# A change to a kernel

A Trainium2 kernel in raw Bass for eight cores. Each change is traced through the code before it is run; then its result is given, and at the end why.

## The inputs

From the reference program:

~~~python
kernel_name = 'mk_sandwich_d1_jaxref_1024_6b09c0'
def setup_inputs(seed: int = 0):
    np.random.seed(seed)
    _w = jnp.asarray
    def _L0_attn_setup():
        import jax, jax.numpy as jnp
        import numpy as np
        import math
        DIM_EMB = 1024
        KSQRT = math.sqrt(DIM_EMB)
        key = jax.random.key(seed)
        ks = jax.random.split(key, 7)
        b, t, e, d = (4, 4096, DIM_EMB, 1024)
        s = 1.0 / math.sqrt(e)
        return {'x': jax.random.normal(ks[0], (b, t, e), dtype=jnp.float32), 'Wq': jax.random.normal(ks[1], (d, e), dtype=jnp.float32) * s, 'bq': jax.random.normal(ks[2], (d,), dtype=jnp.float32) * s, 'Wk': jax.random.normal(ks[3], (d, e), dtype=jnp.float32) * s, 'bk': jax.random.normal(ks[4], (d,), dtype=jnp.float32) * s, 'Wv': jax.random.normal(ks[5], (d, e), dtype=jnp.float32) * s, 'bv': jax.random.normal(ks[6], (d,), dtype=jnp.float32) * s}
    _L0_attn_in = _L0_attn_setup()
    def _L0_ffn_setup():
        import jax, jax.numpy as jnp
        import numpy as np
        QB = 127.0
        EPS = 1e-05
        def _ste(x, q):
            return x + jax.lax.stop_gradient(q - x)
        def bitlinear(x, W, b):
            w_scale = jnp.clip(jnp.mean(jnp.abs(W)), EPS, None)
            Wq = _ste(W, jnp.clip(jnp.round(W / w_scale), -1.0, 1.0) * w_scale)
            x_scale = jnp.clip(jnp.max(jnp.abs(x), axis=-1, keepdims=True), EPS, None)
            xq = _ste(x, jnp.clip(jnp.round(x * (QB / x_scale)), -QB - 1.0, QB) * (x_scale / QB))
            return jnp.einsum('bnd,hd->bnh', xq, Wq) + b
        key = jax.random.key(seed)
        k0, k1, k2 = jax.random.split(key, 3)
        B, N, D = (8, 4096, 1024)
        H = int(D * 4.0)
        x = jax.random.normal(k0, (B, N, D), dtype=jnp.float32)
        W1 = jax.random.normal(k1, (H, D), dtype=jnp.float32) * 0.02
        b1 = jnp.zeros((H,), dtype=jnp.float32)
        W2 = jax.random.normal(k2, (D, H), dtype=jnp.float32) * 0.02
        b2 = jnp.zeros((D,), dtype=jnp.float32)
        return {'x': x, 'W1': W1, 'b1': b1, 'W2': W2, 'b2': b2}
    _L0_ffn_in = _L0_ffn_setup()
    _d = {
        "L0_attn_x": _L0_attn_in["x"],
        "L0_attn_Wq": _L0_attn_in["Wq"],
        "L0_attn_bq": _L0_attn_in["bq"],
        "L0_attn_Wk": _L0_attn_in["Wk"],
        "L0_attn_bk": _L0_attn_in["bk"],
        "L0_attn_Wv": _L0_attn_in["Wv"],
        "L0_attn_bv": _L0_attn_in["bv"],
        "L0_ffn_W1": _L0_ffn_in["W1"],
        "L0_ffn_b1": _L0_ffn_in["b1"],
        "L0_ffn_W2": _L0_ffn_in["W2"],
        "L0_ffn_b2": _L0_ffn_in["b2"],
    }
    _x0 = _d["L0_attn_x"]
    _d["L0_attn_x"] = jax.random.normal(jax.random.fold_in(jax.random.key(seed), 1), (1, 16384, 1024), dtype=_x0.dtype)
    del _x0
    return _d
~~~

## The kernel

This version passes the check below. Parts that the changes do not touch are left out, as marked.

~~~python
import numpy as np
from contextlib import ExitStack
import concourse.bass as bass
import concourse.mybir as mybir
from concourse.bass_utils import run_bass_kernel_spmd
F32 = mybir.dt.float32
F16 = mybir.dt.float16
BF16 = mybir.dt.bfloat16
F8 = mybir.dt.float8e4
AF = mybir.ActivationFunctionType
ALU = mybir.AluOpType
AX = mybir.AxisListType.X
P = 128
E = 1024
H = 4096
S_TOT = 16384
NCORES = 8
QOWN = S_TOT // NCORES
EC = E // P
HC = H // P
NT_OWN = QOWN // P
NT_ALL = S_TOT // P
NB = 2 * (S_TOT // E)
NU = 4 * NB
EPS = 1e-5
QB = 127.0
ROUND = 1536.0
KIB = 1024
A11, A12, A21, A22, S1, S2, S4 = 0, 4, 8, 12, 16, 20, 24
S3 = A21
LO, HI, T1, T2, T3 = 0, 8, 16, 20, 24
VRING = 20
FIRST_ABS, FIRST_TERN = 70, 97
def pieces(first, u):
    k = u - first
    if k < 0:
        return range(0)
    return range(min(64, k * 5 // 2), min(64, (k + 1) * 5 // 2))
def own(n):
    return 8 * (n // 8) + (n % 8) // 2 + 4 * (n % 2)
def build_program():
    nc = bass.Bass("TRN2", target_bir_lowering=False)
    x_in = nc.dram_tensor("x_in", [S_TOT, E], F32, kind="ExternalInput").ap()
    wq_in = nc.dram_tensor("wq_in", [E, E], F32, kind="ExternalInput").ap()
    wk_in = nc.dram_tensor("wk_in", [E, E], F32, kind="ExternalInput").ap()
    wvt = nc.dram_tensor("wvt", [E, E], F32, kind="ExternalInput").ap()
    w1t = nc.dram_tensor("w1t", [E, H], F32, kind="ExternalInput").ap()
    w2t = nc.dram_tensor("w2t", [H, E], F32, kind="ExternalInput").ap()
    bq_in = nc.dram_tensor("bq_in", [E], F32, kind="ExternalInput").ap()
    bk_in = nc.dram_tensor("bk_in", [E], F32, kind="ExternalInput").ap()
    bv_in = nc.dram_tensor("bv_in", [E], F32, kind="ExternalInput").ap()
    b1_in = nc.dram_tensor("b1_in", [H], F32, kind="ExternalInput").ap()
    b2_in = nc.dram_tensor("b2_in", [E], F32, kind="ExternalInput").ap()
    y_out = nc.dram_tensor("y_out", [QOWN, E], F32, kind="ExternalOutput").ap()
    xn_scr = nc.dram_tensor("xn_scr", [NT_ALL, P, E], F16, kind="Internal").ap()
    k_scr = nc.dram_tensor("k_scr", [64, P, 28, P], F16, kind="Internal").ap()
    gq_scr = nc.dram_tensor("gq_scr", [P, 4, 16, P], F16, kind="Internal").ap()
    zn_scr = nc.dram_tensor("zn_scr", [NT_OWN, P, E], F16, kind="Internal").ap()
    w1_scr = nc.dram_tensor("w1_scr", [EC, P, H], F8, kind="Internal").ap()
    w2_scr = nc.dram_tensor("w2_scr", [HC, P, E], F8, kind="Internal").ap()
    with ExitStack() as ctx:
        probe = nc.alloc_sbuf_tensor("base_probe", [P, 8], F32)
        SB_BASE = None
        for a_ in nc.m.functions[0].allocations:
            try:
                if a_.memorylocations[0].name == "base_probe":
                    SB_BASE = int(a_.memorylocations[0].addr)
# ... lines 68 to 70 left out
        SB_LIMIT = SB_BASE + 212832
        cursor = [(SB_BASE + 64 + 63) // 64 * 64]
        def region(nbytes):
            off = cursor[0]
            cursor[0] = off + (nbytes + 31) // 32 * 32
            assert cursor[0] <= SB_LIMIT, (cursor[0], SB_LIMIT)
            return off
        def at(name, shape, dtype, off):
            return nc.alloc_sbuf_tensor_at(name, list(shape), dtype,
                                           offset=off).ap()
        R_K = [0, 0]
        R_K[0] = region(28 * KIB)
        R_G = region(4 * KIB)
        R_X = region(16 * KIB)
        R_K[1] = region(28 * KIB)
        R_Q = region(28 * KIB)
        R_Z = region(32 * KIB)
        R_V = region(40 * KIB)
        R_C = region(8 * KIB)
        R_U = region(6 * KIB)
        R_P = region(4 * KIB)
        R_PT = region(4 * KIB)
        R_N = region(2 * KIB)
        kb = [at(f"kb{i}", [P, 4, 28, P], F16, R_K[i]) for i in range(2)]
        xst = [at(f"xst{i}", [P, 2, E], F32, R_X + 8 * KIB * i)
               for i in range(2)]
        xst += [at(f"xst{i + 2}", [P, 2, E], F32, R_K[1] + 8 * KIB * i)
                for i in range(2)]
        qa = at("qa", [P, 4, 28, P], F16, R_Q)
        z_acc = at("z_acc", [P, 8, E], F32, R_Z)
        vb = at("vb", [P, VRING, E], F16, R_V)
        cb = [at(f"cb{i}", [P, E], F32, R_C + 4 * KIB * i) for i in range(2)]
        p1s = at("p1s", [P, 512], F32, R_U)
        u2 = at("u2", [P, 512], F32, R_U + 2 * KIB)
        wb = at("wb", [P, 512], F32, R_U + 4 * KIB)
        pb = [at(f"pb{i}", [P, E], F16, R_P + 2 * KIB * i) for i in range(2)]
        pt = [at(f"pt{i}", [P, EC, P], F16, R_PT + 2 * KIB * i)
              for i in range(2)]
        wst = [at(f"wst{i}", [P, E], F32, R_X + (4 + 4 * i) * KIB)
               for i in range(3)]
        w16 = [at(f"w16{i}", [P, E], F16, o) for i, o in enumerate(
            (R_G, R_G + 2 * KIB, R_V + 38 * KIB))]
        w8 = [at(f"w8{i}", [P, E], F8, R_V + (32 + i) * KIB) for i in range(2)]
        zn = [[at(f"zn0{i}", [P, E], F16, R_X + 2 * KIB * i)
               for i in range(2)],
              [at("zn10", [P, E], F16, R_V + 38 * KIB),
               at("zn11", [P, E], F16, R_N)]]
        wq_f = at("wq_f", [P, EC, E], F32, R_K[1] + 16 * KIB)
        wk_f = [at(f"wk_f{i}", [P, 2, E], F32, o) for i, o in enumerate(
            (R_Q + 20 * KIB, R_K[0] + 16 * KIB, R_P, R_V + 24 * KIB))]
        wq_b = at("wq_b", [P, EC, E], BF16, R_Z)
        wk_b = at("wk_b", [P, EC, E], BF16, R_Z + 16 * KIB)
        m_lo = at("m_lo", [P, 4, E], BF16, R_V + 32 * KIB)
# ... lines 124 to 141 left out
        b2 = at("b2", [P, E], F32, R_V + 24 * KIB)
        xr = [at("xr0", [P, E], F32, R_U), at("xr1", [P, E], F32, R_V + 28 * KIB)]
        zt = [at("zt0", [P, EC, P], F16, R_U + 4 * KIB),
              at("zt1", [P, EC, P], F16, R_V + 36 * KIB)]
        xq = [at(f"xq{i}", [P, E], F16, R_P + 2 * KIB * i) for i in range(2)]
        xqt = [at(f"xqt{i}", [P, EC, P], F16, R_PT + 2 * KIB * i)
               for i in range(2)]
        hf = at("hf", [P, H], F32, R_Z)
        hq = at("hq", [P, H], F16, R_Z + 16 * KIB)
        hqt = at("hqt", [P, HC, P], F16, R_Z + 24 * KIB)
        def cols(name, shape):
            n = int(np.prod(shape))
            return at(name, [P] + list(shape), F32, region(4 * n))
        ones_f = cols("ones_f", [P])
        mhalf = cols("mhalf", [2])
        half = cols("half", [1])
        minus1 = cols("minus1", [2])
        c_round = cols("c_round", [1])
        c_unround = cols("c_unround", [1])
        ident = at("ident", [P, P], F16, region(2 * P))
        bqc = cols("bqc", [EC])
        bqb = at("bqb", [P, EC], BF16, region(2 * EC))
        bcol = cols("bcol", [EC])
        bqs = cols("bqs", [EC])
        bsq = cols("bsq", [EC])
        fsq = cols("fsq", [16])
        ftot = cols("ftot", [2])
# ... lines 169 to 205 left out
        s2 = cols("s2", [4])
        ps_a = ExitStack()
        X = [ps_a.enter_context(nc.psum_tensor(f"X{i}", [P, 512], F32))
             for i in range(4)]
        Z = [ps_a.enter_context(nc.psum_tensor(f"Z{i}", [P, 512], F32))
             for i in range(3)]
        tb = ps_a.enter_context(nc.psum_tensor("tb", [P, EC, P], F16))
        ps_a.close()
        ps_b = ExitStack()
        mb = [ps_b.enter_context(nc.psum_tensor(f"mb{i}", [P, 512], F32))
              for i in range(8)]
        ps_b.close()
        ps_c = ExitStack()
        gb = [ps_c.enter_context(nc.psum_tensor(f"gb{i}", [P, 512], F32))
              for i in range(4)]
        ts = [ps_c.enter_context(nc.psum_tensor(f"ts{i}", [P, EC, P], F16))
              for i in range(4)]
        ps_c.close()
        ps_d = ExitStack()
        pj = ps_d.enter_context(nc.psum_tensor("pj", [P, E], F32))
        dn = ps_d.enter_context(nc.psum_tensor("dn", [P, E], F32))
        up = [ps_d.enter_context(nc.psum_tensor(f"up{i}", [P, 512], F32))
              for i in range(3)]
        ps_d.close()
        def sem(name):
            return ctx.enter_context(nc.semaphore(name))
        g_self = sem("g_self")
        g_bq = sem("g_bq")
        g_id = sem("g_id")
        bqc_ld = sem("bqc_ld")
        wq_ld = [sem(f"wq_ld{i}") for i in range(4)]
# ... lines 237 to 250 left out
        kc_d = sem("kc_d")
        kc_a = sem("kc_a")
# ... lines 253 to 280 left out
        t_mm = sem("t_mm")
        a_tb = sem("a_tb")
# ... lines 283 to 325 left out
        def prod(u, k):
            return 7 * u + (1, 6, 5, 7, 2, 3, 4).index(k) + 1
        def landed(n, ring):
            return 16 * (n // ring + 1)
        def w_src(w):
            if w < 32:
                c, q = w // 4, w % 4
                return w1t[c * P:(c + 1) * P, q * E:(q + 1) * E]
            return w2t[(w - 32) * P:(w - 31) * P, :]
        def w_dst(w):
            if w < 32:
                c, q = w // 4, w % 4
                return w1_scr[c][:, q * E:(q + 1) * E]
            return w2_scr[w - 32]
        x_t = x_in.rearrange("(t p) e -> t p e", p=P)
        def rescaled(u):
            return max(0, u - 3) if u < 64 else 60 + max(0, u - 67)
        def vslot(bb, kt):
            if bb < 16:
                return (2 * (4 * bb + kt % 4) + kt // 4) % VRING
            return 8 * ((bb + 1) % 2) + kt
        def x_buf(p):
            if p in (2, 3):
                return p, 16
            return p % 2, 16 if p < 2 else 16 * (p // 2)
        order = []
        for u in range(NU):
# ... lines 353 to 358 left out
        for t in range(NT_OWN + 1):
# ... lines 360 to 362 left out
                order += [("x", t + 1)]
            if t + 3 < NT_OWN:
                order += [("z", t + 3)]
        turn = {what: n for n, what in enumerate(order)}
        def pair(p):
            return 8 * (p // 4 % 16) + p % 4, 8 * (p // 4 % 16) + p % 4 + 4
        def m_rows(e_):
            return m_lo[:, e_, :] if e_ < 4 else m_hi[:, e_ - 4, :]
        with nc.Block() as block:
            @block.gpsimd
            def _(g):
                g.memset(ones_f[:], 1.0).then_inc(g_self, 1)
                g.memset(mhalf[:], -0.5).then_inc(g_self, 1)
                g.memset(half[:], 0.5).then_inc(g_self, 1)
                g.memset(minus1[:], -1.0).then_inc(g_self, 1)
                g.memset(c_round[:], ROUND).then_inc(g_self, 1)
                g.memset(c_unround[:], -ROUND).then_inc(g_self, 1)
                g.memset(ident[:], 0.0).then_inc(g_id, 1)
                for c in range(EC):
                    g.dma_start(out=bqc[:, c:c + 1],
                                in_=bq_in[c * P:(c + 1) * P].rearrange(
                                    "(p o) -> p o", o=1)).then_inc(bqc_ld, 16)
                g.wait_ge(g_self, 6)
                g.wait_ge(bqc_ld, 16 * EC)
                g.tensor_scalar(out=bqb[:], in0=bqc[:], scalar1=1.0,
                                scalar2=0.0, op0=ALU.mult, op1=ALU.add
                                ).then_inc(g_bq, 1)
                g.wait_ge(g_id, 1)
                g.affine_select(out=ident[:], in_=ident[:],
                                compare_op=ALU.not_equal, fill=1.0, base=0,
                                pattern=[[-1, P]], channel_multiplier=1
                                ).then_inc(g_id, 1)
                n_g = [6]
                def done(ins):
                    ins.then_inc(g_self, 1)
                    n_g[0] += 1
                    g.wait_ge(g_self, n_g[0])
# ... lines 400 to 435 left out
                def key_sums(p):
                    k = kb[p // 4 % 2][:, p % 4]
                    if p < 8:
                        g.wait_ge(kc_d, p + 1)
                        g.wait_ge(kc_a, p + 1)
                    else:
                        g.wait_ge(a_tb, turn["k", p, 1] + 1)
                    g.tensor_tensor(out=k[:, T1:T1 + 4, :],
                                    in0=k[:, HI:HI + 4, :],
# ... lines 445 to 453 left out
                def last_key_sum(p):
                    k = kb[p // 4 % 2][:, p % 4]
                    g.tensor_tensor(out=k[:, HI:HI + 4, :],
                                    in0=k[:, LO + 4:LO + 8, :],
                                    in1=k[:, T2:T2 + 4, :], op=ALU.subtract
                                    ).then_inc(t_ok, 1)
# ... lines 460 to 479 left out
                def weight_load(n):
                    if n < 3:
                        g.wait_ge(a_xs, NT_ALL)
                    elif n < 67:
                        g.wait_ge(a_ab, n - 2)
                    else:
                        g.wait_ge(a_rw, n - 66)
                    g.dma_start(out=wst[n % 3][:], in_=w_src(n % 64)
                                ).then_inc(wl_ld[n % 3], 16)
# ... lines 489 to 512 left out
                def max_step(u):
                    bb, pr = u // 4, u % 4
                    if bb % 16 == 0:
                        return
                    g.wait_ge(d_nb, u + 1)
                    if rescaled(u) > 1:
                        g.wait_ge(a_al, rescaled(u) - 1)
                    g.tensor_tensor(out=dnb[:], in0=nbm[:, bb % 2, pr, :],
                                    in1=nbm[:, (bb + 1) % 2, pr, :],
                                    op=ALU.subtract).then_inc(g_dn, 1)
# ... lines 523 to 587 left out
                def add_x(t):
                    g.wait_ge(a_n2, t + 1)
                    g.wait_ge(xr_ld[t % 2], landed(t, 2))
                    if t >= 5:
                        g.wait_ge(y_st[t % 5], landed(t - 5, 5))
                    g.tensor_tensor(out=x2[t % 5][:], in0=zb[t % 2][:],
                                    in1=xr[t % 2][:], op=ALU.add
                                    ).then_inc(g_x2, 1)
                def add_y(t):
                    g.wait_ge(a_on, t + 1)
                    g.tensor_tensor(out=x2[t % 5][:], in0=ob[t % 2][:],
                                    in1=x2[t % 5][:], op=ALU.add
                                    ).then_inc(g_y, 1)
# ... lines 601 to 617 left out
            def _(s):
                def load_x(p):
                    i, _ = x_buf(p)
                    if p in (4, 5):
                        s.wait_ge(a_xs, 2 * (p - 4) + 2)
                    elif p > 5:
                        s.wait_ge(a_xs, 2 * (p - 2) + 2)
                    t = pair(p)[0]
                    s.dma_start(
                        out=xst[i][:],
                        in_=x_t[t:t + 5:4].rearrange("t p e -> p t e")
                    ).then_inc(x_ld[i], 16)
                def store_xn(p):
                    lo, t = 2 * p % VRING, pair(p)[0]
                    s.wait_ge(a_xs, 2 * p + 2)
                    s.dma_start(
                        out=xn_scr[t:t + 5:4].rearrange("t p e -> p t e"),
                        in_=vb[:, lo:lo + 2, :]).then_inc(xn_st[p % 4], 16)
                def store_k(p):
                    s.wait_ge(t_ok, p + 1)
                    s.dma_start(out=k_scr[p], in_=kb[p // 4 % 2][:, p % 4]
                                ).then_inc(k_st[p % 8], 16)
                def load_k(p):
                    bb = p // 4
                    s.wait_ge(k_st[p % 8], 16 * ((p - 64) // 8 + 1))
                    s.wait_ge(prod_mm, prod(4 * bb - 5, 4))
                    s.dma_start(out=kb[bb % 2][:, p % 4], in_=k_scr[p - 64]
                                ).then_inc(k_ld[bb % 2], 16)
                def load_v(bb):
                    b = bb - 16
                    for i in range(4):
                        s.wait_ge(xn_st[i], 16 * (b + 1))
                    s.wait_ge(pv, 16 * (bb - 1))
                    for h in range(2):
                        t0 = 8 * b + 4 * h
                        s.dma_start(
                            out=vb[:, vslot(bb, 4 * h):vslot(bb, 4 * h) + 4, :],
                            in_=xn_scr[t0:t0 + 4].rearrange("t p e -> p t e")
                        ).then_inc(v_ld[bb % 2], 16)
                def store_q(n):
                    if n % 2 == 0:
                        s.wait_ge(gt_d, n // 2 + 1)
                    else:
                        s.wait_ge(gt_a, n // 2 + 1)
                    s.dma_start(out=gq_scr[:, :, n % 16, :],
                                in_=gst[:, n % 8]
                                ).then_inc(gq_st[n % 8], 16)
                def store_zn(u, i):
                    k = 4 * (u // 64) + u % 4
                    s.wait_ge(d_zn[i], k + 1)
                    s.dma_start(out=zn_scr[2 * k + i], in_=zn[u // 64][i][:]
                                ).then_inc(zn_st[i], 16)
                def load_zl(t):
                    s.wait_ge(zn_st[t % 2], 16 * (t // 2 + 1))
                    if t >= 2:
                        s.wait_ge(t_mm, turn["z", t - 2] + 1)
                    else:
                        s.wait_ge(pv, 4 * 124)
                    s.dma_start(out=zl[t % 2][:], in_=zn_scr[t]
                                ).then_inc(zl_ld[t % 2], 16)
# ... lines 678 to 759 left out
                def load_xr(t):
                    s.wait_ge(g_x2, t - 1)
                    s.dma_start(out=xr[t % 2][:],
                                in_=x_t[own(t)]
                                ).then_inc(xr_ld[t % 2], 16)
                def store_y(t):
                    s.wait_ge(g_y, t + 1)
                    s.dma_start(out=y_out[own(t) * P:(own(t) + 1) * P, :],
                                in_=x2[t % 5][:]).then_inc(y_st[t % 5], 16)
# ... lines 769 to 785 left out
            def _(pe):
                for h in range(2):
                    cs = slice(h * 512, h * 512 + 512)
                    for d in range(EC):
                        if h == 0:
                            pe.wait_ge(wq_ct, d + 1)
                        pe.wait_ge(wk_ct, EC * h + d + 1)
                        for e_ in range(EC):
                            if h == 1 and d == 0 and e_ % 2 == 0:
                                pe.wait_ge(m_cpd, e_ // 2 + 1)
                            if h == 1 and d == 0 and e_ % 2 == 1:
                                pe.wait_ge(m_cpa, e_ // 2 + 1)
                            mm = pe.matmul(mb[e_][:],
                                           wq_b[:, d, e_ * P:(e_ + 1) * P],
                                           wk_b[:, d, cs], start=(d == 0),
                                           stop=(d == EC - 1))
                            if d == EC - 1:
                                mm.then_inc(m_mm, 1)
                pe.wait_ge(g_bq, 1)
                pe.wait_ge(m_cpa, 6)
                for c in range(EC):
                    for d in range(EC):
                        mm = pe.matmul(gb[3][:, c:c + 1],
                                       wk_b[:, d, c * P:(c + 1) * P],
                                       bqb[:, d:d + 1], start=(d == 0),
                                       stop=(d == EC - 1))
                mm.then_inc(bq_mm, 1)
                def own_keys(n):
                    lo = 2 * (n // 2) + n % 2
                    pe.wait_ge(a_xs, n + 1)
                    if n >= 4 and n % 2 == 0:
                        pe.wait_ge(kc_d, n // 2 - 1)
                    elif n >= 4:
                        pe.wait_ge(kc_a, n // 2 - 1)
                    for c in range(EC):
                        mm = pe.transpose(ts[n % 4][:, c, :],
                                          vb[:, lo, c * P:(c + 1) * P],
                                          ident[:])
                    mm.then_inc(t0_mm, 1)
                def query_rows(n):
                    b, i, c = n // 16, n // 8 % 2, n % 8
                    if n >= 4 and n % 2 == 0:
                        pe.wait_ge(gt_d, n // 2 - 1)
                    elif n >= 4:
                        pe.wait_ge(gt_a, n // 2 - 1)
                    if n % 16 == 0:
                        pe.wait_ge(kc_d, 4 * b + 4)
                        pe.wait_ge(kc_a, 4 * b + 4)
                    for e_ in range(EC):
                        mm = pe.matmul(gb[n % 4][:],
                                       m_rows(e_)[:, c * P:(c + 1) * P],
                                       kb[b][:, :, 8 * i + e_, :],
                                       start=(e_ == 0), stop=(e_ == EC - 1))
                    mm.then_inc(gt_mm, 1)
                pe.wait_ge(g_id, 2)
                pe.wait_ge(m_cpd, 8)
                pe.wait_ge(m_cpa, 8)
                for n in range(4):
                    own_keys(n)
                pe.wait_ge(d_ft, 1)
                pe.matmul(gb[2][:, 0:2], ones_f[:], ftot[:], start=True,
# ... lines 847 to 854 left out
                for n in range(16, 32):
                    query_rows(n)
                def product(bank, q, a, k, first, last):
                    for c in range(4):
                        mm = pe.matmul(bank[:], q[:, a + c, :], k[:, :, c, :],
                                       start=(first and c == 0),
                                       stop=(last and c == 3),
                                       skip_group_check=not first)
                    return mm
                def turn_tile(what, tile):
                    pe.wait_ge(a_tb, turn[what])
                    for c in range(EC):
                        mm = pe.transpose(tb[:, c, :],
                                          tile[:, c * P:(c + 1) * P],
                                          ident[:])
                    mm.then_inc(t_mm, 1)
                def turn_p(u, i):
                    pe.wait_ge(a_p[i], u + 1)
                    turn_tile(("p", u, i), pb[i])
                def turn_k(p, i):
                    pe.wait_ge(a_xs, 2 * p + i + 1)
                    turn_tile(("k", p, i), vb[:, 2 * p % VRING + i])
                def turn_z(t):
                    pe.wait_ge(zl_ld[t % 2], landed(t, 2))
                    turn_tile(("z", t), zl[t % 2])
                def scores(u):
                    bb, pr = u // 4, u % 4
                    q, k = qa[:, pr], kb[bb % 2]
                    if bb % 16 == 0:
                        pe.wait_ge(qs_ok, 4 * (bb // 16) + pr + 1)
# ... lines 885 to 891 left out
                    if u:
                        pe.wait_ge(a_c11, u)
                    product(X[0], q, A11, k[:, :, LO:LO + 4], True,
                            True).then_inc(prod_mm, 1)
                    if u:
# ... lines 897 to 921 left out
                def values(u, i, h):
                    bb, pr = u // 4, u % 4
                    n = 4 * u + 2 * i + h
                    pe.wait_ge(a_tb, turn["p", u, i] + 1)
                    if n >= 3:
                        pe.wait_ge(d_z, n - 2)
# ... lines 928 to 930 left out
                    for kt in range(EC):
                        mm = pe.matmul(Z[n % 3][:], pt[i][:, kt, :],
                                       vb[:, vslot(bb, kt), cs],
                                       start=(kt == 0), stop=(kt == EC - 1))
                    mm.then_inc(pv, 1)
                for u in range(NU):
                    scores(u)
# ... lines 938 to 958 left out
                def project(t):
                    bank = dn if t == 1 else pj
                    pe.wait_ge(a_tb, turn["z", t] + 1)
                    if t == 0:
                        pe.wait_ge(wv_ld, 16 * EC)
# ... lines 964 to 970 left out
                    for h in range(2):
                        cs = slice(h * 512, h * 512 + 512)
                        for e_ in range(EC):
                            mm = pe.matmul(bank[:, cs], zt[t % 2][:, e_, :],
                                           wv[:, e_, cs], start=(e_ == 0),
                                           stop=(e_ == EC - 1))
                    mm.then_inc(pj_mm, 1)
                def turn_x(t):
                    pe.wait_ge(a_xq, t + 1)
                    turn_tile(("x", t), xq[t % 2])
                def ff_up(t):
                    pe.wait_ge(a_tb, turn["x", t] + 1)
                    if t == 0:
                        pe.wait_ge(w1_ld, 16 * EC)
                    for j in range(8):
# ... lines 986 to 990 left out
                        for e_ in range(EC):
                            mm = pe.matmul(up[n % 3][:], xqt[t % 2][:, e_, :],
                                           w1[:, e_, j * 512:(j + 1) * 512],
                                           start=(e_ == 0),
                                           stop=(e_ == EC - 1))
                        mm.then_inc(up_mm, 1)
                        if t and j % 2 == 1:
                            k = j // 2
# ... lines 999 to 1001 left out
                def ff_down(t, k):
# ... lines 1003 to 1005 left out
                    elif k == 0:
                        pe.wait_ge(d_o, t)
                    pe.wait_ge(a_tb, turn["h", t, k] + 1)
                    for c in range(8 * k, 8 * k + 8):
                        for h in range(2):
                            cs = slice(h * 512, h * 512 + 512)
                            mm = pe.matmul(dn[:, cs], hqt[:, c, :],
                                           w2[:, c, cs], start=(c == 0),
                                           stop=(c == HC - 1))
                    mm.then_inc(dn_ck, 1)
                project(0)
                turn_p(NU - 1, 0)
# ... lines 1018 to 1043 left out
            def _(v):
                n_v = [0]
                def done(ins):
                    ins.then_inc(d_self, 1)
                    n_v[0] += 1
                    v.wait_ge(d_self, n_v[0])
# ... lines 1050 to 1062 left out
                def ln_pair(lp):
                    ln_tile(lp, 0)
                    ln_tile(lp, 1)
                def m_evict(h):
                    cs = slice(h * 512, h * 512 + 512)
                    for e_ in range(0, EC, 2):
                        v.wait_ge(m_mm, EC * h + e_ + 1)
                        v.tensor_copy(out=m_rows(e_)[:, cs], in_=mb[e_][:]
                                      ).then_inc(m_cpd, 1)
                def m_squares(h):
                    cs = slice(h * 512, h * 512 + 512)
                    for e_ in range(0, EC, 2):
                        k = 2 * e_ + h
                        v.wait_ge(m_cpd, 4 * h + e_ // 2 + 1)
                        done(v.scalar_tensor_tensor(
                            out=sq_d[:], in0=m_rows(e_)[:, cs], scalar=1.0,
                            in1=m_rows(e_)[:, cs], op0=ALU.mult, op1=ALU.mult,
                            accum_out=fsq[:, k:k + 1]))
                def cast_q(d):
                    v.wait_ge(wq_ld[d // 2], 16)
                    v.tensor_copy(out=wq_b[:, d, :], in_=wq_f[:, d, :]
                                  ).then_inc(wq_ct, 1)
                def own_keys(n):
                    v.wait_ge(t0_mm, n + 1)
                    v.tensor_copy(out=kb[n // 8][:, n // 2 % 4, LO:LO + 8, :],
                                  in_=ts[n % 4][:]).then_inc(kc_d, 1)
                def query_rows(n):
                    i, c = n // 8 % 2, n % 8
                    v.wait_ge(gt_mm, n + 1)
                    if n == 0:
                        v.wait_ge(g_sc, 1)
                    if n >= 24:
                        v.wait_ge(gq_st[n % 8], 16)
                    v.tensor_scalar(
                        out=qa[:, :, 8 * i + c, :] if n < 16 else gst[:, n % 8],
                        in0=gb[n % 4][:].rearrange("p (r t) -> p r t", r=4),
                        scalar1=gsc[:], scalar2=bqs[:, c:c + 1], op0=ALU.mult,
                        op1=ALU.add).then_inc(gt_d, 1)
# ... lines 1101 to 1221 left out
                def weight_scales():
                    v.wait_ge(ws_mm, 1)
                    v.tensor_scalar(out=wsc[:], in0=X[2][:, 0:2],
                                    scalar1=1.0 / (H * E), scalar2=EPS,
                                    op0=ALU.mult, op1=ALU.max
                                    ).then_inc(ws_cp, 1)
                    v.wait_ge(ws_cp, 1)
                    v.reciprocal(out=winv[:], in_=wsc[:])
                    v.tensor_scalar(out=dq[:], in0=wsc[:], scalar1=1.0 / QB,
                                    scalar2=None, op0=ALU.mult
                                    ).then_inc(ws_ok, 1)
                def clip(w):
                    v.wait_ge(a_rw, w + 1)
                    v.tensor_scalar(out=w16[w % 3][:], in0=w16[w % 3][:],
                                    scalar1=ROUND - 1.0, scalar2=ROUND + 1.0,
                                    op0=ALU.max, op1=ALU.min
                                    ).then_inc(d_cl, 1)
# ... lines 1239 to 1262 left out
                def stats(k, src):
                    v.bn_stats(out=f_st[:, k, 0, :], in_=src[:, 0:512])
                    done(v.bn_stats(out=f_st[:, k, 1, :],
                                    in_=src[:, 512:1024]))
                    v.bn_aggr(out=f_mv[:, k, :], in_=f_st[:, k, :, :]
                              ).then_inc(d_f[k], 1)
                def add_bv(t):
                    v.wait_ge(pj_mm, t + 1)
                    if t == 0:
                        v.wait_ge(bb_ld, 32)
                        for i in range(2):
                            v.wait_ge(a_p[i], NU)
                    if t >= 2:
                        v.wait_ge(a_xq, t - 1)
                    v.tensor_tensor(out=zb[t % 2][:],
                                    in0=dn[:] if t == 1 else pj[:], in1=bv[:],
                                    op=ALU.add).then_inc(d_a, 1)
                def stats_b(t):
                    v.wait_ge(d_a, t + 1)
                    if t:
                        v.wait_ge(a_n2, t)
                    stats(0, zb[t % 2])
                def stats_c(t):
                    v.wait_ge(g_x2, t + 1)
                    if t:
                        v.wait_ge(a_x3, t)
                    stats(1, x2[t % 5])
# ... lines 1290 to 1317 left out
                def h_max(t, k):
                    v.wait_ge(a_ge, 4 * t + k + 1)
                    v.reduce_max(out=hmx[:, k:k + 1],
                                 in_=hf[:, k * E:(k + 1) * E], axis=AX,
                                 apply_absolute_value=True).then_inc(d_am, 1)
                def quant_h(t):
                    c, c4 = slice(t % 2, t % 2 + 1), slice(t % 4, t % 4 + 1)
                    v.wait_ge(d_am, 4 * t + 4)
                    done(v.reduce_max(out=hm[:, c], in_=hmx[:], axis=AX))
                    done(v.tensor_scalar_max(out=hm[:, c], in0=hm[:, c],
                                              scalar1=EPS))
                    v.tensor_tensor(out=s2[:, c4], in0=hm[:, c],
                                    in1=dq[:, 1:2], op=ALU.mult)
                    done(v.reciprocal(out=hinv[:, c], in_=hm[:, c]))
                    v.tensor_scalar(out=hinv[:, c], in0=hinv[:, c], scalar1=QB,
                                    scalar2=None, op0=ALU.mult
                                    ).then_inc(d_cm, 1)
# ... lines 1335 to 1385 left out
            def _(a):
                def cast_k(h, d):
                    cs = slice(h * 512, h * 512 + 512)
                    a.wait_ge(wk_ld[h][d // 2], 16)
                    a.copy(out=wk_b[:, d, cs], in_=wk_f[d // 2][:, d % 2, cs]
                           ).then_inc(wk_ct, 1)
                def m_evict(h):
                    cs = slice(h * 512, h * 512 + 512)
                    for e_ in range(1, EC, 2):
                        a.wait_ge(m_mm, EC * h + e_ + 1)
                        a.copy(out=m_rows(e_)[:, cs], in_=mb[e_][:]
                               ).then_inc(m_cpa, 1)
                def m_squares(h):
                    cs = slice(h * 512, h * 512 + 512)
                    for e_ in range(1, EC, 2):
                        k = 2 * e_ + h
                        a.wait_ge(m_cpa, 4 * h + e_ // 2 + 1)
                        if 4 * h + e_ // 2:
                            a.wait_ge(a_sq, 4 * h + e_ // 2)
                        a.activation(out=sq_a[:, 0:512], in_=m_rows(e_)[:, cs],
                                     func=AF.Square,
                                     accum_out=fsq[:, k:k + 1]
                                     ).then_inc(a_sq, 1)
                def normalise(p):
                    r, lo = p % 2, 2 * p % VRING
                    b, _ = x_buf(p)
                    a.wait_ge(g_ln, p + 1)
# ... lines 1413 to 1416 left out
                    for i in range(2):
                        a.activation(out=vb[:, lo + i, :], in_=xst[b][:, i, :],
                                     func=AF.Identity,
                                     bias=lnb[:, r, i:i + 1],
                                     scale=rstd[:, r, i:i + 1]
                                     ).then_inc(a_xs, 1)
                def own_keys(n):
                    a.wait_ge(t0_mm, n + 1)
                    a.copy(out=kb[n // 8][:, n // 2 % 4, HI:HI + 8, :],
                           in_=ts[n % 4][:]).then_inc(kc_a, 1)
                def query_rows(n):
                    i, c = n // 8 % 2, n % 8
                    a.wait_ge(gt_mm, n + 1)
                    if n == 1:
                        a.wait_ge(g_sc, 1)
                        a.wait_ge(bq_cp, 2)
                    if n >= 24:
                        a.wait_ge(gq_st[n % 8], 16)
                    a.activation(
                        out=qa[:, :, 8 * i + c, :] if n < 16 else gst[:, n % 8],
                        in_=gb[n % 4][:].rearrange("p (r t) -> p r t", r=4),
                        func=AF.Identity, scale=gsc[:], bias=bqs[:, c:c + 1]
                    ).then_inc(gt_a, 1)
# ... lines 1440 to 1463 left out
                def turned_p(u, i):
                    a.wait_ge(t_mm, turn["p", u, i] + 1)
                    if u:
                        a.wait_ge(pv, 4 * u - 2 + 2 * i)
                    else:
                        for n in range(4 * i, 4 * i + 4):
                            a.wait_ge(gq_st[n], 32)
                    a.copy(out=pt[i][:], in_=tb[:]).then_inc(a_tb, 1)
                def turned_k(p, i):
                    bb = p // 4
                    a.wait_ge(t_mm, turn["k", p, i] + 1)
                    a.wait_ge(prod_mm, prod(4 * bb - 5, 4))
                    a.wait_ge(k_st[p % 8], 16 * (p // 8))
                    a.copy(out=kb[bb % 2][:, p % 4, 8 * i:8 * i + 8, :],
                           in_=tb[:]).then_inc(a_tb, 1)
                def turned_z(t):
                    a.wait_ge(t_mm, turn["z", t] + 1)
                    if t == 0:
                        a.wait_ge(d_c12, NU)
                        a.wait_ge(d_c22, NU)
                    if t >= 2:
                        a.wait_ge(pj_mm, t - 1)
                    a.copy(out=zt[t % 2][:], in_=tb[:]).then_inc(a_tb, 1)
                def turned_x(t):
                    a.wait_ge(t_mm, turn["x", t] + 1)
                    if t >= 2:
                        a.wait_ge(up_mm, 8 * (t - 1))
                    else:
                        a.wait_ge(pv, 4 * NU)
                    a.activation(out=xqt[t % 2][:], in_=tb[:],
                                 func=AF.Identity, bias=c_unround[:]
                                 ).then_inc(a_tb, 1)
                def turned_h(t, k):
                    a.wait_ge(t_mm, turn["h", t, k] + 1)
                    if t:
                        a.wait_ge(dn_ck, 4 * (t - 1) + k + 1)
                    a.activation(out=hqt[:, 8 * k:8 * k + 8, :], in_=tb[:],
                                 func=AF.Identity, bias=c_unround[:]
                                 ).then_inc(a_tb, 1)
                def rescale(u):
                    if u // 4 % 16 == 0:
                        return
                    a.wait_ge(g_dn, rescaled(u))
                    a.activation(out=alpha[:, u % 4, :], in_=dnb[:],
                                 func=AF.Exp).then_inc(a_al, 1)
                def weight_abs(w):
                    a.wait_ge(wl_ld[w % 3], landed(w, 3))
                    a.activation(out=wst[w % 3][:], in_=wst[w % 3][:],
                                 func=AF.Abs, accum_out=asum[:, w:w + 1]
                                 ).then_inc(a_ab, 1)
                def weight_round(w):
                    n, o = 64 + w, w // 32
                    a.wait_ge(wl_ld[n % 3], landed(n, 3))
                    if w == 0:
                        a.wait_ge(ws_ok, 1)
                    if w >= 3:
                        a.wait_ge(a_w8, w - 2)
                    a.activation(out=w16[w % 3][:], in_=wst[n % 3][:],
                                 func=AF.Identity, bias=c_round[:],
                                 scale=winv[:, o:o + 1]).then_inc(a_rw, 1)
                def weight_fp8(w):
                    a.wait_ge(d_cl, w + 1)
                    if w >= 2:
                        a.wait_ge(w8_st[w % 2], 16 * (w // 2))
                    a.activation(out=w8[w % 2][:], in_=w16[w % 3][:],
                                 func=AF.Identity, bias=c_unround[:], saturate=False
                                 ).then_inc(a_w8, 1)
                for u in range(NU):
                    bb, pr = u // 4, u % 4
                    a.wait_ge(prod_mm, prod(u, 1))
                    if u:
                        a.wait_ge(d_u2, u)
                    a.copy(out=p1s[:], in_=X[0][:]).then_inc(a_p1, 1)
                    if u:
                        turned_p(u - 1, 0)
# ... lines 1539 to 1558 left out
                    for i in range(2):
                        if u:
                            a.wait_ge(t_mm, turn["p", u - 1, i] + 1)
                        else:
                            for n in range(8):
# ... lines 1564 to 1574 left out
                def norm_b(t):
                    a.wait_ge(g_f[0], t + 1)
                    a.activation(out=zb[t % 2][:], in_=zb[t % 2][:],
                                 func=AF.Identity, bias=f_nb[:, 0:1],
                                 scale=f_rs[:, 0:1]).then_inc(a_n2, 1)
                def norm_c(t):
                    a.wait_ge(g_f[1], t + 1)
                    a.activation(out=zb[t % 2][:], in_=x2[t % 5][:],
                                 func=AF.Identity, bias=f_nb[:, 1:2],
                                 scale=f_rs[:, 1:2]).then_inc(a_x3, 1)
                def norm_o(t):
                    a.wait_ge(g_f[2], t + 1)
                    a.activation(out=ob[t % 2][:], in_=ob[t % 2][:],
                                 func=AF.Identity, bias=f_nb[:, 2:3],
                                 scale=f_rs[:, 2:3]).then_inc(a_on, 1)
                def round_x(t):
                    a.wait_ge(d_d, t + 1)
                    if t == 0:
                        for i in range(2):
                            a.wait_ge(t_mm, turn["p", NU - 1, i] + 1)
                    if t >= 2:
                        a.wait_ge(t_mm, turn["x", t - 2] + 1)
                    a.activation(out=xq[t % 2][:], in_=zb[t % 2][:],
                                 func=AF.Identity, bias=c_round[:],
                                 scale=xinv[:, t % 2:t % 2 + 1]
                                 ).then_inc(a_xq, 1)
                def gelu(t, k):
                    a.wait_ge(d_hb, 8 * t + 2 * k + 2)
                    a.activation(out=hf[:, k * E:(k + 1) * E],
                                 in_=hf[:, k * E:(k + 1) * E], func=AF.Gelu
                                 ).then_inc(a_ge, 1)
                def round_h(t, k):
                    if k == 0:
                        a.wait_ge(d_cm, t + 1)
                    if t:
                        a.wait_ge(t_mm, turn["h", t - 1, k] + 1)
                    a.activation(out=hq[:, k * E:(k + 1) * E],
                                 in_=hf[:, k * E:(k + 1) * E],
                                 func=AF.Identity, bias=c_round[:],
                                 scale=hinv[:, t % 2:t % 2 + 1]
                                 ).then_inc(a_hq, 1)
# ... lines 1616 to 1645 left out
_NC_CACHE = {}
# ... lines 1647 to 1675 left out
~~~

## The check

Each version is built for the chip and then run in the instruction-level simulator with its race detector on. The run must end, and the outputs must be finite and agree with the reference within bounds. A version can fail by a data race, a semaphore race, a deadlock, NaN or inf, wrong values, a read of memory that it has not written, or a refusal by the build. The simulator fills memory that was never written with NaN and refuses most reads of bytes that still belong to an earlier tile. The race detector takes semaphore waits and drains, with what follows from them, as order. Queue order serves between TensorE's matmuls and transposes, except in the row-tile case below; on another engine it does not order a compute instruction's write after an earlier compute instruction's read, whatever the distance. It also counts as data races, when nothing orders them, two engines on one PSUM bank and 32-partition quadrant, reads included; two matmuls from different row tiles of one tiling mode into one bank and quadrant; and two Pool instructions in which different Q7 cores both read or both write the same 16 partitions, the cores being counted from each operand's start partition. A wait on an engine's compute instruction covers its earlier compute instructions. Most reads of SBUF or PSUM bytes last written under another tensor's name are refused, padding included.

## Change 1, to the kernel above

~~~diff
--- before.py
+++ after.py
@@ -99,6 +99,7 @@
         qa = at("qa", [P, 4, 28, P], F16, R_Q)
         z_acc = at("z_acc", [P, 8, E], F32, R_Z)
         vb = at("vb", [P, VRING, E], F16, R_V)
+        vw = vb.bitcast(F32)
         cb = [at(f"cb{i}", [P, E], F32, R_C + 4 * KIB * i) for i in range(2)]
         p1s = at("p1s", [P, 512], F32, R_U)
         u2 = at("u2", [P, 512], F32, R_U + 2 * KIB)
@@ -159,6 +160,7 @@
         c_round = cols("c_round", [1])
         c_unround = cols("c_unround", [1])
         ident = at("ident", [P, P], F16, region(2 * P))
+        ident_w = cols("ident_w", [P])
         bqc = cols("bqc", [EC])
         bqb = at("bqb", [P, EC], BF16, region(2 * EC))
         bcol = cols("bcol", [EC])
@@ -366,6 +368,15 @@
         turn = {what: n for n, what in enumerate(order)}
         def pair(p):
             return 8 * (p // 4 % 16) + p % 4, 8 * (p // 4 % 16) + p % 4 + 4
+        def words(bank):
+            return bank[:].rearrange("p c t -> p (c t)").bitcast(F32).rearrange(
+                "p (c t) -> p c t", c=4)
+        def emb(e_):
+            o = 256 * (e_ // 2) + e_ % 2
+            return slice(o, o + 255, 2)
+        def apart(bank):
+            return bank[:].rearrange("p c t -> p (c t)").rearrange(
+                "p (c t s) -> p c s t", c=4, s=2)
         def m_rows(e_):
             return m_lo[:, e_, :] if e_ < 4 else m_hi[:, e_ - 4, :]
         with nc.Block() as block:
@@ -378,6 +389,7 @@
                 g.memset(c_round[:], ROUND).then_inc(g_self, 1)
                 g.memset(c_unround[:], -ROUND).then_inc(g_self, 1)
                 g.memset(ident[:], 0.0).then_inc(g_id, 1)
+                g.memset(ident_w[:], 0.0).then_inc(g_id, 1)
                 for c in range(EC):
                     g.dma_start(out=bqc[:, c:c + 1],
                                 in_=bq_in[c * P:(c + 1) * P].rearrange(
@@ -387,7 +399,11 @@
                 g.tensor_scalar(out=bqb[:], in0=bqc[:], scalar1=1.0,
                                 scalar2=0.0, op0=ALU.mult, op1=ALU.add
                                 ).then_inc(g_bq, 1)
-                g.wait_ge(g_id, 1)
+                g.wait_ge(g_id, 2)
+                g.affine_select(out=ident_w[:], in_=ident_w[:],
+                                compare_op=ALU.not_equal, fill=1.0, base=0,
+                                pattern=[[-1, P]], channel_multiplier=1
+                                ).then_inc(g_id, 1)
                 g.affine_select(out=ident[:], in_=ident[:],
                                 compare_op=ALU.not_equal, fill=1.0, base=0,
                                 pattern=[[-1, P]], channel_multiplier=1
@@ -796,7 +812,7 @@
                             if h == 1 and d == 0 and e_ % 2 == 1:
                                 pe.wait_ge(m_cpa, e_ // 2 + 1)
                             mm = pe.matmul(mb[e_][:],
-                                           wq_b[:, d, e_ * P:(e_ + 1) * P],
+                                           wq_b[:, d, emb(e_)],
                                            wk_b[:, d, cs], start=(d == 0),
                                            stop=(d == EC - 1))
                             if d == EC - 1:
@@ -806,7 +822,7 @@
                 for c in range(EC):
                     for d in range(EC):
                         mm = pe.matmul(gb[3][:, c:c + 1],
-                                       wk_b[:, d, c * P:(c + 1) * P],
+                                       wk_b[:, d, emb(c)],
                                        bqb[:, d:d + 1], start=(d == 0),
                                        stop=(d == EC - 1))
                 mm.then_inc(bq_mm, 1)
@@ -817,10 +833,10 @@
                         pe.wait_ge(kc_d, n // 2 - 1)
                     elif n >= 4:
                         pe.wait_ge(kc_a, n // 2 - 1)
-                    for c in range(EC):
-                        mm = pe.transpose(ts[n % 4][:, c, :],
-                                          vb[:, lo, c * P:(c + 1) * P],
-                                          ident[:])
+                    for c in range(4):
+                        mm = pe.transpose(words(ts[n % 4])[:, c, :],
+                                          vw[:, lo, c * P:(c + 1) * P],
+                                          ident_w[:])
                     mm.then_inc(t0_mm, 1)
                 def query_rows(n):
                     b, i, c = n // 16, n // 8 % 2, n % 8
@@ -833,11 +849,11 @@
                         pe.wait_ge(kc_a, 4 * b + 4)
                     for e_ in range(EC):
                         mm = pe.matmul(gb[n % 4][:],
-                                       m_rows(e_)[:, c * P:(c + 1) * P],
+                                       m_rows(e_)[:, emb(c)],
                                        kb[b][:, :, 8 * i + e_, :],
                                        start=(e_ == 0), stop=(e_ == EC - 1))
                     mm.then_inc(gt_mm, 1)
-                pe.wait_ge(g_id, 2)
+                pe.wait_ge(g_id, 4)
                 pe.wait_ge(m_cpd, 8)
                 pe.wait_ge(m_cpa, 8)
                 for n in range(4):
@@ -873,7 +889,12 @@
                     turn_tile(("p", u, i), pb[i])
                 def turn_k(p, i):
                     pe.wait_ge(a_xs, 2 * p + i + 1)
-                    turn_tile(("k", p, i), vb[:, 2 * p % VRING + i])
+                    pe.wait_ge(a_tb, turn["k", p, i])
+                    for c in range(4):
+                        mm = pe.transpose(words(tb)[:, c, :],
+                                          vw[:, 2 * p % VRING + i,
+                                             c * P:(c + 1) * P], ident_w[:])
+                    mm.then_inc(t_mm, 1)
                 def turn_z(t):
                     pe.wait_ge(zl_ld[t % 2], landed(t, 2))
                     turn_tile(("z", t), zl[t % 2])
@@ -1084,8 +1105,10 @@
                                   ).then_inc(wq_ct, 1)
                 def own_keys(n):
                     v.wait_ge(t0_mm, n + 1)
-                    v.tensor_copy(out=kb[n // 8][:, n // 2 % 4, LO:LO + 8, :],
-                                  in_=ts[n % 4][:]).then_inc(kc_d, 1)
+                    v.tensor_copy(
+                        out=kb[n // 8][:, n // 2 % 4, LO:LO + 8, :].rearrange(
+                            "p (c s) t -> p c s t", s=2),
+                        in_=apart(ts[n % 4])).then_inc(kc_d, 1)
                 def query_rows(n):
                     i, c = n // 8 % 2, n % 8
                     v.wait_ge(gt_mm, n + 1)
@@ -1422,8 +1445,10 @@
                                      ).then_inc(a_xs, 1)
                 def own_keys(n):
                     a.wait_ge(t0_mm, n + 1)
-                    a.copy(out=kb[n // 8][:, n // 2 % 4, HI:HI + 8, :],
-                           in_=ts[n % 4][:]).then_inc(kc_a, 1)
+                    a.copy(
+                        out=kb[n // 8][:, n // 2 % 4, HI:HI + 8, :].rearrange(
+                            "p (c s) t -> p c s t", s=2),
+                        in_=apart(ts[n % 4])).then_inc(kc_a, 1)
                 def query_rows(n):
                     i, c = n // 8 % 2, n % 8
                     a.wait_ge(gt_mm, n + 1)
@@ -1474,8 +1499,10 @@
                     a.wait_ge(t_mm, turn["k", p, i] + 1)
                     a.wait_ge(prod_mm, prod(4 * bb - 5, 4))
                     a.wait_ge(k_st[p % 8], 16 * (p // 8))
-                    a.copy(out=kb[bb % 2][:, p % 4, 8 * i:8 * i + 8, :],
-                           in_=tb[:]).then_inc(a_tb, 1)
+                    a.copy(
+                        out=kb[bb % 2][:, p % 4, 8 * i:8 * i + 8, :].rearrange(
+                            "p (c s) t -> p c s t", s=2),
+                        in_=apart(tb)).then_inc(a_tb, 1)
                 def turned_z(t):
                     a.wait_ge(t_mm, turn["z", t] + 1)
                     if t == 0:
~~~

### Trace

1. Hunks in order.
- `vw = vb.bitcast(F32)`: a [P, 20, 512] word view of `vb`.
- `ident_w`: new fp32 [P, 128] column tile, 512 bytes per partition.
- `words`, `emb`, `apart`: view and slice helpers.
- Pool: a second memset and a second `affine_select`, both on `g_id`; the wait goes from 1 to 2.
- PE: `emb` replaces contiguous 128-column slices in the M product, the bq product and `query_rows`.
- PE `own_keys` and `turn_k`: four fp32 transposes instead of eight fp16 ones, into `ts[n % 4]` and `tb`.
- PE wait on `g_id` goes from 2 to 4.
- Vector `own_keys`, scalar `own_keys` and `turned_k`: copies read `apart(bank)` and write a four-dimensional view of `kb`.

2. Space. `ident_w` adds 512 bytes. The large regions sum to 200 KiB = 204800, and the limit is 212832 above the base, which leaves under 8 KiB for the small tiles. Lines 169 to 205 hold many of those and are left out, so the total cannot be formed. The printed small tiles, `ones_f` 512, `ident` 256 and about a dozen of 32 or 64, come to a little over 1.1 KiB. Nothing printed shows an overflow.

3. `g_id` counts. `memset(ident)` and `memset(ident_w)` give 1 and 2. `g.wait_ge(g_id, 2)` can be met only by both, because the two selects follow it in Pool's stream. The selects give 3 and 4, and PE waits for 4, meaning both selects are complete whichever finishes first. The selects touch different tensors, each in place after its memset. All start at partition 0, so each Q7 core stays on its own 16 partitions. `g_self` still reaches 6 before `wait_ge(g_self, 6)`, and `n_g = [6]` still agrees. Closed.

4. What does a word transpose deliver? Word w of a row holds elements 2w (low half) and 2w+1 (high half). Transpose c takes words 128c to 128c+127, so partition t afterwards holds, for each token, elements 256c+2t and 256c+2t+1. `words(bank)[:, c, :]` is 128 fp32 columns, and four of them fill 2048 bytes, exactly one bank (`ts` and `tb` are 8×128×2 = 2048 bytes). In bytes, token t of block c lies at 512c+4t, low half first. `apart` splits the 1024 halves as (c t s): offset 256c+2t+s halves = 512c+4t+2s bytes, and yields [c, s, token]. The destination `(c s)` is chunk 2c+s. Chunk e on partition i therefore holds embedding 256(e//2)+2i+e%2.

5. Does `emb` match? For e=0: start 0, stop 255, step 2, so 0..254, 128 entries. For e=5: o=513, entries 513..767. For e=7: o=769, stop 1024, last 1023, in bounds. The value at i is 256(e//2)+e%2+2i, the same map. Closed.

6. Is the permutation applied on both sides? M rows: `wq_b[:, d, emb(e_)]` makes partition i of `m_rows(e_)` the permuted row, with columns in natural order from `cs`. `query_rows` contracts those rows with `kb` chunk 8i+e_, permuted the same way, and picks columns `emb(c)`, so query chunk c comes out in permuted order. The keys used in `product` are the chunks of step 4. The bias column c uses `wk_b[:, d, emb(c)]`, so `bqs[:, c]` is in the same order. `m_squares` sums every element, so it does not see order. The block product splits chunks 0–3 and 4–7 on both operands, so the inner product is preserved. `score_scale` and `query_sums` are left out. P and z still go through `turn_tile` with `ident`, and values still read `vb` naturally through `vslot`; neither touches the permutation.

7. Are partial columns ready? In the bq product `emb(c)` for c=0..3 stays within columns 0..511 and for 4..7 within 512..1023. By then PE has waited for `wk_ct` up to 16. `query_rows` runs after `m_cpd` 8 and `m_cpa` 8, so all of M is copied. In the first M half, `wq_ct >= d+1` covers the whole row d that `emb` reads. Closed.

8. Is the transpose legal and exact? Input, identity and output are all fp32. The Trainium skill (PSUM) says transposes write the input dtype uncast, and its warning about two-slot pairing concerns 1- and 2-byte elements only. Could a word be an fp32 NaN or inf? That needs high-half bits 14..7 all ones, which includes all five fp16 exponent bits, hence an fp16 inf or NaN; normalised rows have none. An fp32-subnormal word needs the odd element below about 7.6e-6 in magnitude. If such a word were flushed, its even partner would be lost as well; the skill does not say, but that is a few elements per million in a sum of 1024 terms. A negative-zero word losing its sign has no effect.

9. Could `has_written` turn a word transpose into an add? The Trainium skill's PSUM page lets an fp32 transpose set bits, unlike 16-bit ones. The printed call passes no flag, so its default is not visible. Each transpose is its own group in separate columns, and `first_mm` clears bits, not data, so block 0 survives the clear by blocks 1–3. Closed for that ordinary start.

10. Strided PSUM reads. `apart` starts at element-aligned addresses, and s=1 sits at 2 bytes past a word; the skill states that such 16-bit reads are right on VectorE and ScalarE. Writes go to SBUF in fp16. Three free dimensions, [4, 2, 128], are used on each side with equal counts. Strided bf16 weights at step 2 lie within the column step range the TensorE page gives for fast load.

11. Ordering. In `own_keys`, n=0 to 3 write `ts` banks that `mb4` to `mb7` used before, after PE's waits for `m_cpd` 8 and `m_cpa` 8. n=4 waits `kc_d >= 1` and n=5 waits `kc_a >= 1`; for n=15, `kc_a >= 6` covers n=11 in bank 3. These lines are unchanged, and `t0_mm` sits on the last of four ordered transposes. `turn_k` now carries `wait_ge(a_tb, turn["k", p, i])` itself, the line `turn_tile` had, and increments `t_mm` once. The copies keep one increment each.

12. Names and written bytes. `vw` is a bitcast of `vb`, and `words` and `apart` are views of the same bank, so the writer's name is kept. `own_keys` reads slot n ≤ 15 after `a_xs >= n+1`. `turn_k` reads slot 2p%20+i after `a_xs >= 2p+i+1`. All 512 words of a row are written as 1024 halves.

13. Weighing. The riskiest new access is the half-word read of an fp32-transposed bank, closed by `apart` matching `emb` index for index and by the waits `t0_mm` and `t_mm`. What remains is the unsummed 512 bytes and the handling of rare subnormal words. The forecast is that the version passes.

Verdict before the run: it passes the check (chance of passing: 82 in 100).

### Result

The version passed the check. It also gave the right result on a Trainium2 chip.

## Why change 1 passed

A near version read memory that it had not written, or went out of bounds:

~~~text
RuntimeError: Attempt to read data for psum tensor tsp1 (id: 38) accessed memory that's potentially conflicting with
  - tsw1 (line 239, 
~~~

From that version to this one (the hunks that bear on the fault; 4 others are left out):

~~~diff
--- before.py
+++ after.py
@@ -231,13 +221,7 @@
         gb = [ps_c.enter_context(nc.psum_tensor(f"gb{i}", [P, 512], F32))
               for i in range(4)]
-        tsp = [ps_c.enter_context(nc.psum_tensor(f"tsp{i}", [P, 4, 2 * P], F16))
-               for i in range(4)]
+        ts = [ps_c.enter_context(nc.psum_tensor(f"ts{i}", [P, EC, P], F16))
+              for i in range(4)]
         ps_c.close()
-        ps_v = ExitStack()
-        for i in range(4):
-            ps_v.enter_context(nc.psum_tensor(f"below{i}", [P, 512], F32))
-        tsw = [ps_v.enter_context(nc.psum_tensor(f"tsw{i}", [P, 4, P], F32))
-               for i in range(4)]
-        ps_v.close()
         ps_d = ExitStack()
         pj = ps_d.enter_context(nc.psum_tensor("pj", [P, E], F32))
@@ -385,9 +369,13 @@
         def pair(p):
             return 8 * (p // 4 % 16) + p % 4, 8 * (p // 4 % 16) + p % 4 + 4
+        def words(bank):
+            return bank[:].rearrange("p c t -> p (c t)").bitcast(F32).rearrange(
+                "p (c t) -> p c t", c=4)
         def emb(e_):
             o = 256 * (e_ // 2) + e_ % 2
             return slice(o, o + 255, 2)
         def apart(bank):
-            return bank[:].rearrange("p c (t s) -> p c s t", s=2)
+            return bank[:].rearrange("p c t -> p (c t)").rearrange(
+                "p (c t s) -> p c s t", c=4, s=2)
         def m_rows(e_):
             return m_lo[:, e_, :] if e_ < 4 else m_hi[:, e_ - 4, :]
@@ -847,5 +835,5 @@
                         pe.wait_ge(kc_a, n // 2 - 1)
                     for c in range(4):
-                        mm = pe.transpose(tsw[n % 4][:, c, :],
+                        mm = pe.transpose(words(ts[n % 4])[:, c, :],
                                           vw[:, lo, c * P:(c + 1) * P],
                                           ident_w[:])
@@ -1121,5 +1109,5 @@
                         out=kb[n // 8][:, n // 2 % 4, LO:LO + 8, :].rearrange(
                             "p (c s) t -> p c s t", s=2),
-                        in_=apart(tsp[n % 4])).then_inc(kc_d, 1)
+                        in_=apart(ts[n % 4])).then_inc(kc_d, 1)
                 def query_rows(n):
                     i, c = n // 8 % 2, n % 8
@@ -1461,5 +1449,5 @@
                         out=kb[n // 8][:, n // 2 % 4, HI:HI + 8, :].rearrange(
                             "p (c s) t -> p c s t", s=2),
-                        in_=apart(tsp[n % 4])).then_inc(kc_a, 1)
+                        in_=apart(ts[n % 4])).then_inc(kc_a, 1)
                 def query_rows(n):
                     i, c = n // 8 % 2, n % 8
~~~

The easiest place to break was the handoff in PSUM. TensorE writes 4-byte words, while the copies read the same bytes as fp16 halves.

The near version gave each side its own tensor. `pe.transpose(tsw[n % 4][:, c, :], ...)` wrote, and `apart(tsp[n % 4])` read, `tsp` and `tsw` being allocated over the same banks. Its run stopped on a read of `tsp1` "potentially conflicting with" `tsw1`. The reader is likely the scalar `own_keys`, since the `kc_a` waits pair it with odd n. The deciding rule is the check's: most reads of bytes last written under another tensor's name are refused, this copy's read among them.

Here `words(ts[n % 4])` and `apart(ts[n % 4])` are both views of one `ts`, so the name is kept. `words(tb)` and `apart(tb)` share the one name `tb` in the same way.

The values hold because three maps agree. Block c puts elements 256c+2t and 256c+2t+1 on partition t. `apart` sends half s to chunk 2c+s. `emb(e_)` picks 256(e_//2)+e_%2+2i for the M rows, query columns and bias. The key/query inner product is therefore only reordered.

The near version on a chip is not run. This version gave the right result there.

The trace in hindsight. The forecast was right. Step 12 closed the risk that broke the near version: "so the writer's name is kept". Steps 4 to 6 closed the permutation, and step 11 the bank reuse. Step 13 ranked the half-word read as riskiest and credited the maps and waits, leaving the name rule to step 12.



The result settles step 2's unsummed space: the build accepted the extra 512 bytes. It also shows that step 8's rare subnormal words and step 9's unprinted flag default did no harm with these inputs, in the simulator or on the chip. It does not show how such words are treated. Step 6 left `score_scale` and `query_sums` unread; the correct values show that the order survives them.

To carry over. When a change writes a PSUM bank in one dtype and reads it in another, check that both accesses are views of one tensor, not two tensors over the same bytes. Then check that the resulting element order is applied to both operands of every contraction that uses it.
